# Top-k binary mask of row softmaxes, routed through a top-2 MoE

A Trainium2 kernel in raw Bass, and a series of changes to it. Each change is traced through the code, then its result is given.

For each batch the scalar and vector engines turn `v` into scaled row softmaxes, GpSimd fills the diagonal with `LOWEST`, and a threshold search finds a 0/1 mask of `K_TOP` entries, with an exact bitwise search in `general_mask` behind it. Partition sums of the counts go through the tensor engine into `total`, a column of the PSUM tensor `pm`, which also holds `scores`, the transposed masks and the transposed routing weights. The transposed mask `maskT` feeds the router matmuls against `g_parts` and the expert matmuls against weights split into fp16 pairs `w1_hi` and `w1_lo`, scaled by powers of two that `descale` undoes. While batch `b` runs its expert layers, the search for batch `b + 1` is interleaved on the tensor, scalar and vector engines. Explicit semaphores order every handover, with targets computed from the batch, slot, bank and search step.

## The inputs

The reference program's inputs, by name, type and shape:

~~~text
x: float32 [4, 1024, 1024]
fside_BxSx1_0: float32 [4, 1024, 1]
cond_2048: float32 [4, 1024]
L0_ffn_G: float32 [1024, 8]
L0_ffn_gate_w: float32 [8, 128, 1024]
L0_ffn_up_w: float32 [8, 128, 1024]
L0_ffn_down_w: float32 [8, 1024, 128]
L0_ffn_lora_A: float32 [8, 16, 1024]
L0_ffn_lora_B: float32 [8, 1024, 16]
~~~

## The kernel

This version passes the check below.

~~~python
from contextlib import ExitStack
import concourse.bass as bass
from concourse import mybir
ALU = mybir.AluOpType
ACT = mybir.ActivationFunctionType
AX = mybir.AxisListType
F32 = mybir.dt.float32
F16 = mybir.dt.float16
BF16 = mybir.dt.bfloat16
I32 = mybir.dt.int32
U32 = mybir.dt.uint32
P = 128
K_TOP = 10240
SEARCH_STEPS = 10
DVE_COLS = 3072
GUESS = 7.17
SLOPE = 1.3 / 1.92
FLT_TINY = 2.0 ** -100
LOWEST = -3.4028234663852886e38
W_LIFT = 2.0 ** 14
TO_POWER = 2.0 ** 23 + 1.0
ROUTE_LIFT = 2.0 ** 12
def build(nc, x, side, cond, G, gate_w, up_w, down_w, lora_A, lora_B, out):
    B, S, H = x.shape
    E, F, _ = gate_w.shape
    R = lora_A.shape[1]
    C = S // P
    HT = H // P
    NJ = 2 * E + 1
    LORA = 2 * E
    NK = E + 1
    HALVES = 2
    TOK = S // HALVES
    CH = C // HALVES
    SLOTS = HALVES * NK
    N2 = H // TOK
    OUTS = C * N2
    PARTS = 3
    NV = C * S
    ACT_COLS = NV - DVE_COLS
    STEPS = SEARCH_STEPS
    ALONE = 5
    SUMS = STEPS + 2
    assert F == P and E * R == P and E == 8 and TOK == 512 and C == 8 and N2 == 2
    SLOT_SCALE = {1: (0, 1), 2: (2, 3), 3: (4, 5), 4: (6, 7)}
    SLOT_STEP = {5: 1, 6: 2, 7: 3, 8: 4}
    BANK_STEP = {0: 5, 1: 6, 2: 7, 3: 8, 4: 9, 5: 10}
    MASK_BANK, CHECK_BANK = 6, 7
    with ExitStack() as ctx:
        def sb(name, shape, dt):
            return ctx.enter_context(nc.sbuf_tensor(name, shape, dt))
        def ps(name, shape, dt=F32):
            return ctx.enter_context(nc.psum_tensor(name, shape, dt))
        def sem(name):
            return ctx.enter_context(nc.semaphore(name))
        w1_hi = sb("w1_hi", [P, HT, NJ, P], F16)
        w1_lo = sb("w1_lo", [P, HT, NJ, P], F16)
        g_parts = sb("g_parts", [P, HT, PARTS, E], BF16)
        wd = sb("wd", [P, NK, H], F32)
        maskT = sb("maskT", [P, HT, S], F16)
        mask = sb("mask", [P, NV], F16)
        v = sb("v", [P, C, S], F32)
        gated = sb("gated", [P, NK, TOK], F32)
        t_row = sb("t_row", [P, S], F32)
        stage = sb("stage", [P, 2, H], F32)
        act_out = sb("act_out", [P, 2, TOK], F32)
        ones = sb("ones", [P, P], F32)
        neg_half = sb("neg_half", [P, P], F32)
        ident = sb("ident", [P, P], F16)
        pick = sb("pick", [PARTS * E, NK, P], F16)
        wT = sb("wT", [PARTS * E, TOK], F16)
        w_parts = sb("w_parts", [P, C, PARTS, E], F16)
        small = sb("small", [P, 112], F32)
        v_flat = v[:, :, :].rearrange("p c s -> p (c s)")
        w_stage = maskT[:, :, :].rearrange("p a b -> p (a b)").bitcast(F32).rearrange(
            "p (n k) -> p n k", n=4)
        gated_flat = gated[:, :, :].rearrange("p a b -> p (a b)").bitcast(F16)
        half_hi = [gated_flat[:, i * H:(i + 1) * H] for i in range(2)]
        half_lo = [gated_flat[:, (2 + i) * H:(3 + i) * H] for i in range(2)]
        stage_flat = stage[:, :, :].rearrange("p a b -> p (a b)")
        ident32 = stage_flat[:, 0:P]
        g_raw = stage_flat[:, P:P + HT * E].rearrange("p (a e) -> p a e", a=HT)
        g_rest = stage_flat[:, 2 * P:2 * P + HT * E].rearrange("p (a e) -> p a e", a=HT)
        rt = act_out[:, :, :].rearrange("p a b -> p (a b)")
        def rt_part(i, dt=F32):
            return rt[:, i * C * E:(i + 1) * C * E].bitcast(dt).rearrange("p (c e) -> p c e", c=C)
        logits, top8, prob, onehot, rest = (rt_part(i) for i in (0, 1, 3, 4, 5))
        top_at = rt_part(2, U32)
        cells = [0]
        def cell(n=1):
            cells[0] += n
            assert cells[0] <= 112
            return small[:, cells[0] - n:cells[0]]
        descale = cell(NJ + 1)
        expert_no = cell(E)
        neg_max, row_sum, coef, side_t = cell(C), cell(C), cell(C), cell(C)
        z_route = cell(C)
        dve_cnt, act_cnt = cell(), cell()
        lo_pair, hi_pair, now_pair = cell(2), cell(2), cell(2)
        miss_pos, miss_neg = cell(2), cell(2)
        gap, width, t_sum, miss_all = cell(), cell(), cell(), cell()
        w_sum, w_c, w_d, w_scale = cell(2), cell(2), cell(2), cell(2)
        bit, code, cand, flip, keep = cell(), cell(), cell(), cell(), cell()
        part_cnt, all_cnt, eq_cnt, quota, carry, gt_all = (cell() for _ in range(6))
        neg_ones = cell()
        pg = ps("pg", [P, 2, TOK])
        pu = ps("pu", [P, 2, TOK])
        po = ps("po", [P, N2, TOK])
        pwb = ps("pwb", [P, TOK])
        pm = ps("pm", [P, TOK])
        scores = pm[:, 0:C * PARTS * E].rearrange("p (c k e) -> p c e k", c=C, k=PARTS)
        total = pm[:, 200:201]
        wT_ps = pm[0:PARTS * E, TOK // 2:TOK].bitcast(F16)
        turn_ps = pm[:, :].bitcast(F16).rearrange("p (t k) -> p t k", t=HT)
        w_banks = [b.bitcast(F16).rearrange("p (t k) -> p t k", t=HT)
                   for b in (pg[:, 0, :], pg[:, 1, :], pu[:, 0, :], pu[:, 1, :])]
        down_bank = po[:, :, :].rearrange("p a b -> p (a b)").rearrange("p (t k) -> p t k", t=HT)
        x_landed = [sem(f"x_landed{c}") for c in range(C)]
        t_landed, side_landed, g_landed = sem("t_landed"), sem("side_landed"), sem("g_landed")
        w_landed = [sem(f"w_landed{i}") for i in range(3)]
        consts_ready = sem("consts_ready")
        w_summed, w_scaled, hi_cut, w_cut = (sem(n) for n in ("w_summed", "w_scaled", "hi_cut", "w_cut"))
        w_turned, down_turned, w_stored = sem("w_turned"), sem("down_turned"), sem("w_stored")
        g_cut = sem("g_cut")
        max_ready, exp_done, v_scaled, diag_done = (
            sem(n) for n in ("max_ready", "exp_done", "v_scaled", "diag_done"))
        threshold_ready, dve_counted, act_counted, summed = (
            sem(n) for n in ("threshold_ready", "dve_counted", "act_counted", "summed"))
        mask_ready, mask_turned, maskT_ready = (sem(n) for n in ("mask_ready", "mask_turned", "maskT_ready"))
        scores_ready, logits_ready, probs_ready, route_ready, route_turned, route_stored = (
            sem(n) for n in ("scores_ready", "logits_ready", "probs_ready", "route_ready",
                             "route_turned", "route_stored"))
        gate_up_done, act_done, route_spread, gated_ready = (
            sem(n) for n in ("gate_up_done", "act_done", "route_spread", "gated_ready"))
        down_done, out_added = sem("down_done"), sem("out_added")
        residual_landed = [sem(f"residual_landed{i}") for i in range(2)]
        out_stored = [sem(f"out_stored{i}") for i in range(2)]
        x_rows = x.rearrange("b (p c) h -> b p c h", c=C)
        out_rows = out.rearrange("b (p c) h -> b p c h", c=C)
        side_rows = side.rearrange("b (p c) o -> b p (c o)", c=C)
        down_rows = down_w.rearrange("e (t p) f -> e p t f", p=P)
        lora_B_rows = lora_B.rearrange("e (t p) r -> p t e r", p=P)
        lora_A_rows = lora_A.rearrange("e r h -> (e r) h")
        def load_batch(q, n):
            q.dma_start(side_t, side_rows[n]).then_inc(side_landed, 16)
            q.dma_start(t_row[:, :], cond_rows(n)).then_inc(t_landed, 16)
            for c in range(C):
                q.dma_start(v[:, c, :], x_rows[n][:, c, :]).then_inc(x_landed[c], 16)
        def cond_rows(n):
            return cond[n].partition_broadcast(P)
        def act_counts(n, k):
            first = STEPS - ALONE
            if isinstance(n, int) and n == 0:
                return k - ALONE
            return first + STEPS * (n - 1) + k
        block = ctx.enter_context(nc.Block())
        @block.sync
        def _(sp):
            sp.dma_start(g_raw, G.rearrange("(t p) e -> p t e", p=P)).then_inc(g_landed, 16)
            def load_weights(e, lora):
                sp.wait_ge(w_cut, 2 * e)
                if lora:
                    sp.dma_start(w_stage[:, 0, :], lora_A_rows).then_inc(w_landed[0], 16)
                else:
                    sp.dma_start(w_stage[:, 0, :], gate_w[e]).then_inc(w_landed[0], 16)
                    sp.dma_start(w_stage[:, 1, :], up_w[e]).then_inc(w_landed[1], 16)
                sp.wait_ge(down_turned, e)
                tile = w_stage[:, 2, :]
                if lora:
                    for t in range(HT):
                        sp.dma_start(tile[:, t * P:(t + 1) * P].rearrange("p (e r) -> p e r", e=E),
                                     lora_B_rows[:, t]).then_inc(w_landed[2], 16)
                else:
                    sp.dma_start(tile.rearrange("p (t f) -> p t f", t=HT),
                                 down_rows[e]).then_inc(w_landed[2], 16)
            with sp.Fori(0, E) as e:
                load_weights(e, False)
            load_weights(E, True)
            sp.wait_ge(down_turned, NK)
            sp.wait_ge(g_cut, 1)
            def body(b):
                def load_residual(i):
                    sp.dma_start(stage[:, i % 2, :], x_rows[b][:, i, :]).then_inc(
                        residual_landed[i % 2], 16)
                for i in range(2):
                    sp.wait_ge(out_stored[i], 64 * b)
                    load_residual(i)
                for i in range(C):
                    sp.wait_ge(out_added, OUTS * b + N2 * (i + 1))
                    sp.dma_start(out_rows[b][:, i, :], stage[:, i % 2, :]).then_inc(
                        out_stored[i % 2], 16)
                    if i + 2 < C:
                        sp.wait_ge(out_stored[i % 2], 64 * b + 16 * (i // 2 + 1))
                        load_residual(i + 2)
            with sp.Fori(0, B) as b:
                body(b)
            for i in range(2):
                sp.wait_ge(out_stored[i], 64 * B)
        @block.gpsimd
        def _(pool):
            load_batch(pool, 0)
            nc.gpsimd.memset(ones[:, :], 1.0)
            nc.gpsimd.memset(neg_half[:, :], -0.5)
            nc.gpsimd.memset(ident[:, :], 0.0)
            nc.gpsimd.memset(neg_ones, -1.0)
            nc.gpsimd.memset(ident32, 0.0)
            nc.gpsimd.memset(pick[:, :, :], 0.0)
            nc.gpsimd.iota(expert_no.bitcast(I32), pattern=[[1, E]], base=0, channel_multiplier=0)
            pool.drain()
            for eye in (ident[:, :], ident32):
                nc.gpsimd.affine_select(out=eye, in_=eye, compare_op=ALU.not_equal, fill=1.0, base=0,
                                        pattern=[[-1, P]], channel_multiplier=1)
            for part in range(PARTS):
                eng = pick[:, 0:E, :]
                nc.gpsimd.affine_select(out=eng, in_=eng, compare_op=ALU.not_equal,
                                        fill=1.0 / ROUTE_LIFT, base=-part * E,
                                        pattern=[[-1, E], [0, P]], channel_multiplier=1)
                eng = pick[:, E, :].rearrange("p (e r) -> p e r", e=E)
                nc.gpsimd.affine_select(out=eng, in_=eng, compare_op=ALU.not_equal,
                                        fill=1.0 / ROUTE_LIFT, base=-part * E,
                                        pattern=[[-1, E], [0, R]], channel_multiplier=1)
                pool.drain()
            nc.gpsimd.tensor_copy(expert_no, expert_no.bitcast(I32))
            pool.drain()
            pool.sem_inc(consts_ready, 1)
            pool.wait_ge(g_landed, 16)
            rest_of = g_raw
            for part in range(PARTS):
                nc.gpsimd.tensor_copy(g_parts[:, :, part, :], rest_of)
                pool.drain()
                if part < PARTS - 1:
                    nc.gpsimd.tensor_tensor(g_rest, rest_of, g_parts[:, :, part, :], ALU.subtract)
                    pool.drain()
                    rest_of = g_rest
            pool.sem_inc(g_cut, 1)
            def diagonal(n):
                for c in range(C):
                    pool.wait_ge(v_scaled, C * n + c + 1)
                    nc.gpsimd.affine_select(out=v[:, c, :], in_=v[:, c, :], compare_op=ALU.not_equal,
                                            fill=LOWEST, base=c, pattern=[[-1, S]],
                                            channel_multiplier=C).then_inc(diag_done, 1)
            def one_bit(a, c_, d_):
                nc.gpsimd.tensor_scalar(c_, a, TO_POWER, 1.0, ALU.mult, ALU.mult)
                pool.drain()
                nc.gpsimd.tensor_tensor(d_, c_, a, ALU.subtract)
                pool.drain()
                nc.gpsimd.tensor_tensor(a, c_, d_, ALU.subtract)
                pool.drain()
            def cut(e, i):
                s, c_, d_, sc = (a[:, i:i + 1] for a in (w_sum, w_c, w_d, w_scale))
                pool.wait_ge(consts_ready, 1)
                pool.wait_ge(w_summed, 2 * e + i + 1)
                nc.gpsimd.tensor_scalar(s, s, FLT_TINY, 1.0 / W_LIFT, ALU.max, ALU.mult)
                pool.drain()
                one_bit(s, c_, d_)
                nc.gpsimd.tensor_tensor(sc, s, neg_ones, ALU.pow)
                pool.drain()
                one_bit(sc, c_, d_)
                nc.gpsimd.tensor_copy(descale[:, bass.ds(2 * e + i, 1)], s)
                pool.drain()
                pool.sem_inc(w_scaled, 1)
            def low(e, i):
                pool.wait_ge(consts_ready, 1)
                pool.wait_ge(hi_cut, 2 * e + i + 1)
                nc.gpsimd.tensor_scalar(w_stage[:, i, :], w_stage[:, i, :], w_scale[:, i:i + 1], 1.0,
                                        ALU.mult, ALU.mult)
                pool.drain()
                nc.gpsimd.tensor_tensor(half_lo[i], w_stage[:, i, :], half_hi[i],
                                        ALU.subtract).then_inc(w_cut, 1)
            def cut_weights(e, n_tiles):
                for i in range(n_tiles):
                    cut(e, i)
                for i in range(n_tiles):
                    if i == 0:
                        pool.wait_ge(w_turned, 4 * e)
                    low(e, i)
            with pool.Fori(0, E // 2) as e:
                cut_weights(e, 2)
            diagonal(0)
            with pool.Fori(E // 2, E) as e:
                cut_weights(e, 2)
            cut_weights(E, 1)
            with pool.Fori(1, B) as n:
                pool.wait_ge(consts_ready, 1)
                pool.wait_ge(mask_ready, n)
                load_batch(pool, n)
                diagonal(n)
        @block.tensor
        def _(pe):
            pe.wait_ge(consts_ready, 1)
            def sum_partitions(n, k, shared):
                pe.wait_ge(dve_counted, SUMS * n + k + 1)
                if shared:
                    pe.wait_ge(act_counted, act_counts(n, k))
                last = pe.matmul(total, ones[:, :], dve_cnt, start=True, stop=not shared)
                if shared:
                    last = pe.matmul(total, neg_half[:, :], act_cnt, start=False, stop=True)
                last.then_inc(summed, 1)
            def turn_weights(e, n_tiles):
                pe.wait_ge(w_stored, 5 * e)
                for i in range(n_tiles):
                    pe.wait_ge(hi_cut, 2 * e + i + 1)
                    for t in range(HT):
                        last = pe.transpose(w_banks[2 * i][:, t, :],
                                            half_hi[i][:, t * P:(t + 1) * P], ident[:, :])
                    last.then_inc(w_turned, 1)
                    pe.wait_ge(w_cut, 2 * e + i + 1)
                    for t in range(HT):
                        last = pe.transpose(w_banks[2 * i + 1][:, t, :],
                                            half_lo[i][:, t * P:(t + 1) * P], ident[:, :])
                    last.then_inc(w_turned, 1)
            def turn_down(e, landed):
                pe.wait_ge(w_landed[2], landed)
                for t in range(HT):
                    last = pe.transpose(down_bank[:, t, :], w_stage[:, 2, t * P:(t + 1) * P], ident32)
                last.then_inc(down_turned, 1)
            def turn_mask(n, c):
                pe.wait_ge(mask_ready, n + 1)
                pe.wait_ge(maskT_ready, C * n + c)
                for t in range(HT):
                    last = pe.transpose(turn_ps[:, t, :],
                                        mask[:, c * S + t * P:c * S + (t + 1) * P], ident[:, :])
                last.then_inc(mask_turned, 1)
            with pe.Fori(0, E // 2) as e:
                turn_weights(e, 2)
                turn_down(e, 16 * (e + 1))
            sum_partitions(0, 0, False)
            with pe.Fori(E // 2, E) as e:
                turn_weights(e, 2)
                turn_down(e, 16 * (e + 1))
                sum_partitions(0, e - (E // 2 - 1), False)
            turn_weights(E, 1)
            turn_down(E, 16 * (E + HT))
            sum_partitions(0, ALONE, False)
            for k in range(ALONE + 1, STEPS + 1):
                sum_partitions(0, k, True)
            sum_partitions(0, STEPS + 1, False)
            for c in range(C):
                turn_mask(0, c)
            pe.wait_ge(g_cut, 1)
            def body(b, more):
                pe.wait_ge(maskT_ready, C * (b + 1))
                if more:
                    sum_partitions(b + 1, 0, False)
                for c in range(C):
                    for t in range(HT):
                        last = pe.matmul(pm[:, c * PARTS * E:(c + 1) * PARTS * E],
                                         maskT[:, t, c * P:(c + 1) * P],
                                         g_parts[:, t, :, :].rearrange("p k e -> p (k e)"),
                                         start=(t == 0), stop=(t == HT - 1))
                last.then_inc(scores_ready, 1)
                def first_layer(tile, bank, half):
                    for t in range(HT):
                        for w in (w1_hi, w1_lo):
                            last = pe.matmul(bank, w[:, t, tile, :],
                                             maskT[:, t, half * TOK:(half + 1) * TOK],
                                             start=(t == 0 and w is w1_hi),
                                             stop=(t == HT - 1 and w is w1_lo))
                    return last
                def spread_route(half, k):
                    pe.wait_ge(route_stored, HALVES * b + half + 1)
                    pe.wait_ge(gated_ready, SLOTS * b + NK * half + k)
                    pe.matmul(pwb[:, :], pick[:, k, :], wT[:, :], start=True,
                              stop=True).then_inc(route_spread, 1)
                for half in range(HALVES):
                    for s in range(NK):
                        slot = NK * half + s
                        pe.wait_ge(gated_ready, SLOTS * b + max(slot - 1, 0))
                        last = first_layer(2 * s, pg[:, slot % 2, :], half)
                        if s == E:
                            last.then_inc(gate_up_done, 1)
                        if s >= 1:
                            spread_route(half, s - 1)
                        if more and half == 0 and s - 1 in SLOT_STEP:
                            sum_partitions(b + 1, SLOT_STEP[s - 1], True)
                        if s < E:
                            first_layer(2 * s + 1, pu[:, slot % 2, :], half).then_inc(gate_up_done, 1)
                        if s == 0:
                            pe.wait_ge(route_ready, b + 1)
                            if more and half == 1:
                                pe.wait_ge(mask_ready, b + 2)
                            for c in range(CH):
                                last = pe.transpose(
                                    wT_ps[:, c * P:(c + 1) * P],
                                    w_parts[:, half * CH + c, :, :].rearrange("p k e -> p (k e)"),
                                    ident[:, :])
                            last.then_inc(route_turned, 1)
                    spread_route(half, E)
                    for c in range(CH):
                        for n in range(N2):
                            bank = CH * N2 * half + N2 * c + n
                            pe.wait_ge(out_added, OUTS * b + max(bank - 1, 0))
                            for k in range(NK):
                                if c == 0 and n == 0 and k in (0, NK - 2, NK - 1):
                                    pe.wait_ge(gated_ready, SLOTS * b + NK * half + max(k + 1, NK - 2))
                                last = pe.matmul(po[:, n, :], gated[:, k, c * P:(c + 1) * P],
                                                 wd[:, k, n * TOK:(n + 1) * TOK],
                                                 start=(k == 0), stop=(k == NK - 1))
                            last.then_inc(down_done, 1)
                            if not more:
                                continue
                            if half == 0:
                                k_at = bank - 1
                                if k_at == -1:
                                    sum_partitions(b + 1, max(SLOT_STEP.values()), True)
                                elif k_at in BANK_STEP:
                                    sum_partitions(b + 1, BANK_STEP[k_at], True)
                                elif k_at == MASK_BANK:
                                    sum_partitions(b + 1, STEPS + 1, False)
                            else:
                                turn_mask(b + 1, bank - CH * N2)
            with pe.Fori(0, B - 1) as b:
                body(b, True)
            body(B - 1, False)
        @block.scalar
        def _(act):
            def exponentials(n):
                for c in range(C):
                    act.wait_ge(max_ready, 2 * n + c // CH + 1)
                    nc.scalar.activation(v[:, c, :], v[:, c, :], ACT.Exp, bias=neg_max[:, c:c + 1],
                                         accum_out=row_sum[:, c:c + 1]).then_inc(exp_done, 1)
            def count(n, k):
                act.wait_ge(diag_done, C * (n + 1))
                act.wait_ge(threshold_ready, act_threshold(n, k))
                nc.scalar.activation(mask[:, DVE_COLS:NV], v_flat[:, DVE_COLS:NV], ACT.Sign,
                                     bias=now_pair[:, 0:1], scale=-1.0,
                                     accum_out=act_cnt).then_inc(act_counted, 1)
            def act_threshold(n, k):
                return STEPS * n + k
            def store_mask(n, c):
                act.wait_ge(mask_turned, C * n + c + 1)
                nc.scalar.copy(maskT[:, :, c * P:(c + 1) * P], turn_ps).then_inc(maskT_ready, 1)
            def cut_high(e, n_tiles):
                for i in range(n_tiles):
                    act.wait_ge(w_landed[i], 16 * (e + 1))
                    if i == 0:
                        act.wait_ge(w_turned, 4 * e)
                    nc.scalar.activation(half_hi[i], w_stage[:, i, :], ACT.Abs,
                                         accum_out=w_sum[:, i:i + 1]).then_inc(w_summed, 1)
                for i in range(n_tiles):
                    act.wait_ge(w_scaled, 2 * e + i + 1)
                    nc.scalar.activation(half_hi[i], w_stage[:, i, :], ACT.Copy,
                                         scale=w_scale[:, i:i + 1]).then_inc(hi_cut, 1)
            def store_weights(e, n_tiles):
                for i in range(n_tiles):
                    for j, w in enumerate((w1_hi, w1_lo)):
                        act.wait_ge(w_turned, 4 * e + 2 * i + j + 1)
                        nc.scalar.copy(w[:, :, bass.ds(2 * e + i, 1), :].rearrange("p t o k -> p t (o k)"),
                                       w_banks[2 * i + j]).then_inc(w_stored, 1)
                act.wait_ge(down_turned, e + 1)
                nc.scalar.copy(wd[:, bass.ds(e, 1), :].rearrange("p o h -> p (o h)"),
                               po[:, :, :].rearrange("p a b -> p (a b)")).then_inc(w_stored, 1)
            with act.Fori(0, E // 4) as e:
                cut_high(e, 2)
                store_weights(e, 2)
            exponentials(0)
            with act.Fori(E // 4, E) as e:
                cut_high(e, 2)
                store_weights(e, 2)
            cut_high(E, 1)
            store_weights(E, 1)
            for k in range(ALONE + 1, STEPS + 1):
                count(0, k)
            for c in range(C):
                store_mask(0, c)
            def body(b, more):
                if more:
                    exponentials(b + 1)
                act.wait_ge(logits_ready, b + 1)
                nc.scalar.activation(prob, logits, ACT.Exp).then_inc(probs_ready, 1)
                for half in range(HALVES):
                    for s in range(NK):
                        slot = NK * half + s
                        if slot == 0:
                            act.wait_ge(route_ready, b + 1)
                        act.wait_ge(gate_up_done, SLOTS * b + slot + 1)
                        act.wait_ge(gated_ready, SLOTS * b + max(slot - 1, 0))
                        nc.scalar.activation(act_out[:, slot % 2, :], pg[:, slot % 2, :],
                                             ACT.Silu if s < E else ACT.Copy,
                                             scale=descale[:, 2 * s:2 * s + 1]).then_inc(act_done, 1)
                        if s == 0:
                            act.wait_ge(route_turned, HALVES * b + half + 1)
                            nc.scalar.copy(wT[:, :], wT_ps).then_inc(route_stored, 1)
                        if more and half == 0 and s in SLOT_STEP:
                            count(b + 1, SLOT_STEP[s])
                    if more and half == 0:
                        for bank in BANK_STEP:
                            count(b + 1, BANK_STEP[bank])
                    if more and half == 1:
                        for c in range(C):
                            store_mask(b + 1, c)
            with act.Fori(0, B - 1) as b:
                body(b, True)
            body(B - 1, False)
        @block.vector
        def _(dve):
            V = nc.vector
            V.memset(bit, 0.0)
            dve.wait_ge(consts_ready, 1)
            def maxima(n):
                for c in range(C):
                    dve.wait_ge(x_landed[c], 16 * (n + 1))
                    last = V.tensor_reduce(neg_max[:, c:c + 1], v[:, c, :], AX.X, ALU.max, negate=True)
                    if c % CH == CH - 1:
                        last.then_inc(max_ready, 1)
            def side_sum(n):
                dve.wait_ge(side_landed, 16 * (n + 1))
                dve.wait_ge(t_landed, 16 * (n + 1))
                V.tensor_reduce(dve_cnt, side_t, AX.X, ALU.add,
                                apply_absolute_value=True).then_inc(dve_counted, 1)
                V.tensor_reduce(t_sum, t_row[:, :], AX.X, ALU.add, apply_absolute_value=True)
            def coefficients(n):
                dve.wait_ge(exp_done, C * (n + 1))
                V.reciprocal(coef, row_sum)
                dve.drain()
                V.scalar_tensor_tensor(coef, coef, 1.0 / float(S) ** 0.5, side_t, ALU.mult, ALU.mult)
                dve.drain()
            def scale(n, c):
                V.scalar_tensor_tensor(v[:, c, :], v[:, c, :], coef[:, c:c + 1], t_row[:, :],
                                       ALU.mult, ALU.mult).then_inc(v_scaled, 1)
            def first_threshold(n):
                dve.wait_ge(summed, SUMS * n + 1)
                now = now_pair[:, 0:1]
                V.scalar_tensor_tensor(now, total, GUESS / (float(S) ** 3.5), t_sum,
                                       ALU.mult, ALU.mult)
                V.memset(lo_pair[:, 0:1], 0.0)
                V.memset(lo_pair[:, 1:2], 3.0 * K_TOP)
                V.memset(hi_pair[:, 1:2], -float(K_TOP))
                dve.drain()
                V.tensor_scalar(hi_pair[:, 0:1], now, 8.0, None, ALU.mult)
            def next_threshold(n, k, shared):
                dve.wait_ge(summed, SUMS * n + k + 1)
                now, miss = now_pair[:, 0:1], now_pair[:, 1:2]
                V.tensor_scalar(miss, total, (P * ACT_COLS / 2 if shared else 0) - float(K_TOP), None,
                                ALU.add)
                dve.drain()
                for flag, op in ((miss_pos, ALU.is_ge), (miss_neg, ALU.is_lt)):
                    V.tensor_scalar(flag.bitcast(I32), miss.to_broadcast([P, 2]), 0.0, None, op)
                dve.drain()
                V.copy_predicated(lo_pair, miss_pos.bitcast(I32), now_pair)
                V.copy_predicated(hi_pair, miss_neg.bitcast(I32), now_pair)
                dve.drain()
                if k == 1:
                    V.tensor_scalar(gap, miss, SLOPE / K_TOP, -0.4, ALU.mult, ALU.max)
                    V.tensor_scalar(width, miss_pos[:, 0:1].bitcast(I32), 0.002, -0.001,
                                    ALU.mult, ALU.add)
                    dve.drain()
                    V.scalar_tensor_tensor(gap, gap, 1.0, width, ALU.min, ALU.add)
                    dve.drain()
                    V.scalar_tensor_tensor(now, gap, now, now, ALU.mult, ALU.add)
                else:
                    V.tensor_tensor(gap, lo_pair[:, 1:2], hi_pair[:, 1:2], ALU.subtract)
                    V.tensor_tensor(width, hi_pair[:, 0:1], lo_pair[:, 0:1], ALU.subtract)
                    dve.drain()
                    V.reciprocal(gap, gap)
                    dve.drain()
                    V.tensor_tensor(gap, gap, lo_pair[:, 1:2], ALU.mult)
                    dve.drain()
                    V.scalar_tensor_tensor(now, gap, width, lo_pair[:, 0:1], ALU.mult, ALU.add)
            def step(n, k, shared, before_shared):
                if k == 1:
                    first_threshold(n)
                else:
                    next_threshold(n, k - 1, before_shared)
                dve.drain()
                dve.sem_inc(threshold_ready, 1)
                if k == 1:
                    dve.wait_ge(diag_done, C * (n + 1))
                cols = DVE_COLS if shared else NV
                V.tensor_scalar(mask[:, 0:cols], v_flat[:, 0:cols], now_pair[:, 0:1], None,
                                ALU.is_ge, ALU.add, accum_out=dve_cnt).then_inc(dve_counted, 1)
            def make_mask(n):
                next_threshold(n, STEPS, True)
                dve.drain()
                V.tensor_scalar(mask[:, :], v_flat, lo_pair[:, 0:1], None,
                                ALU.is_ge, ALU.add, accum_out=dve_cnt).then_inc(dve_counted, 1)
            def spread(cnt, table):
                for q in range(4):
                    V.tensor_copy(table[0:32, P + 32 * q:P + 32 * (q + 1)],
                                  cnt[32 * q:32 * (q + 1), :].to_broadcast([32, 32]))
                dve.drain()
                V.transpose(table[0:32, 0:P], table[0:32, P:2 * P])
                dve.drain()
                for q in range(1, 4):
                    V.tensor_copy(table[32 * q:32 * (q + 1), 0:P], table[0:32, 0:P])
                dve.drain()
            def general_mask(n):
                table = t_row
                as_int = lambda a: a.bitcast(I32)
                V.memset(as_int(bit), -2 ** 31)
                V.memset(as_int(code), 0)
                dve.drain()
                with dve.Fori(0, 32):
                    V.tensor_tensor(as_int(cand), as_int(code), as_int(bit), ALU.bitwise_or)
                    dve.drain()
                    V.tensor_scalar(as_int(flip), as_int(cand), 31, -1, ALU.arith_shift_right,
                                    ALU.bitwise_xor)
                    dve.drain()
                    V.tensor_scalar(as_int(flip), as_int(flip), -2 ** 31, None, ALU.bitwise_or)
                    dve.drain()
                    V.tensor_tensor(as_int(cand), as_int(cand), as_int(flip), ALU.bitwise_xor)
                    dve.drain()
                    V.tensor_scalar(mask[:, :], v_flat, cand, None, ALU.is_ge, ALU.add,
                                    accum_out=part_cnt)
                    dve.drain()
                    spread(part_cnt, table)
                    V.tensor_reduce(all_cnt, table[:, 0:P], AX.X, ALU.add)
                    dve.drain()
                    V.tensor_scalar(as_int(keep), all_cnt, float(K_TOP), -1.0, ALU.is_ge, ALU.mult)
                    dve.drain()
                    V.tensor_tensor(as_int(keep), as_int(keep), as_int(bit), ALU.bitwise_and)
                    dve.drain()
                    V.tensor_tensor(as_int(code), as_int(code), as_int(keep), ALU.bitwise_or)
                    V.tensor_scalar(bit.bitcast(U32), bit.bitcast(U32), 1, None,
                                    ALU.logical_shift_right)
                    dve.drain()
                V.tensor_scalar(as_int(flip), as_int(code), 31, -1, ALU.arith_shift_right,
                                ALU.bitwise_xor)
                dve.drain()
                V.tensor_scalar(as_int(flip), as_int(flip), -2 ** 31, None, ALU.bitwise_or)
                dve.drain()
                V.tensor_tensor(as_int(cand), as_int(code), as_int(flip), ALU.bitwise_xor)
                dve.drain()
                V.tensor_scalar(mask[:, :], v_flat, cand, None, ALU.is_gt, ALU.add, accum_out=part_cnt)
                dve.drain()
                spread(part_cnt, table)
                V.tensor_reduce(gt_all, table[:, 0:P], AX.X, ALU.add)
                V.tensor_scalar(mask[:, :], v_flat, cand, None, ALU.is_equal, ALU.add,
                                accum_out=eq_cnt)
                dve.drain()
                spread(eq_cnt, table)
                V.tensor_tensor_scan(table[:, P:2 * P], table[:, 0:P], table[:, 0:P], 0.0,
                                     ALU.add, ALU.max)
                dve.drain()
                V.tensor_tensor(table[:, 0:P], table[:, P:2 * P], ident[:, :], ALU.mult)
                dve.drain()
                V.tensor_reduce(quota, table[:, 0:P], AX.X, ALU.add)
                dve.drain()
                V.tensor_tensor(quota, eq_cnt, quota, ALU.subtract)
                dve.drain()
                V.tensor_tensor(quota, quota, gt_all, ALU.subtract)
                dve.drain()
                V.tensor_scalar(quota, quota, float(K_TOP), None, ALU.add)
                V.memset(carry, 0.0)
                dve.drain()
                for c in range(C):
                    tie = mask[:, c * S:(c + 1) * S]
                    V.tensor_tensor_scan(table[:, :], tie, tie, carry, ALU.add, ALU.max)
                    dve.drain()
                    V.tensor_copy(carry, table[:, S - 1:S])
                    V.scalar_tensor_tensor(tie, table[:, :], quota, tie, ALU.is_le, ALU.mult)
                    dve.drain()
                    V.scalar_tensor_tensor(tie, v[:, c, :], cand, tie, ALU.is_gt, ALU.add)
                    dve.drain()
            def check_mask(n):
                dve.wait_ge(summed, SUMS * n + STEPS + 2)
                V.tensor_scalar(miss_all, total, -float(K_TOP), None, ALU.add)
                dve.drain()
                missed = dve.value_load(miss_all[0:1, :].bitcast(I32))
                with dve.If(missed != 0):
                    general_mask(n)
                dve.drain()
                dve.sem_inc(mask_ready, 1)
            maxima(0)
            side_sum(0)
            coefficients(0)
            for c in range(C):
                scale(0, c)
            for k in range(1, STEPS + 1):
                step(0, k, k > ALONE, k - 1 > ALONE)
            make_mask(0)
            check_mask(0)
            def route(b):
                dve.wait_ge(scores_ready, b + 1)
                V.tensor_reduce(logits, scores, AX.X, ALU.add)
                dve.drain()
                for c in range(C):
                    V.max(top8[:, c, :], logits[:, c, :])
                dve.drain()
                for c in range(C):
                    V.max_index(top_at[:, c, :], top8[:, c, :], logits[:, c, :])
                dve.drain()
                V.tensor_tensor(logits, logits, top8[:, :, 0:1].to_broadcast([P, C, E]),
                                ALU.subtract).then_inc(logits_ready, 1)
                number = expert_no.unsqueeze(1).to_broadcast([P, C, E])
                V.tensor_tensor(onehot, number, top_at[:, :, 0:1].to_broadcast([P, C, E]), ALU.is_equal)
                V.tensor_tensor(rest, number, top_at[:, :, 1:2].to_broadcast([P, C, E]), ALU.is_equal)
                dve.drain()
                V.tensor_tensor(onehot, onehot, rest, ALU.add)
                dve.wait_ge(probs_ready, b + 1)
                V.tensor_reduce(z_route, prob, AX.X, ALU.add)
                dve.drain()
                V.reciprocal(z_route, z_route)
                V.scalar_tensor_tensor(rest, prob, ROUTE_LIFT, onehot, ALU.mult, ALU.mult)
                dve.drain()
                V.tensor_tensor(rest, rest, z_route.unsqueeze(2).to_broadcast([P, C, E]), ALU.mult)
                dve.drain()
                for part in range(PARTS):
                    last = V.tensor_copy(w_parts[:, :, part, :], rest)
                    if part < PARTS - 1:
                        dve.drain()
                        V.tensor_tensor(rest, rest, w_parts[:, :, part, :], ALU.subtract)
                        dve.drain()
                last.then_inc(route_ready, 1)
            def gate(b, half, s):
                slot = NK * half + s
                h_act = act_out[:, slot % 2, :]
                dve.wait_ge(act_done, SLOTS * b + slot + 1)
                if s < E:
                    V.scalar_tensor_tensor(h_act, pu[:, slot % 2, :], descale[:, 2 * s + 1:2 * s + 2],
                                           h_act, ALU.mult, ALU.mult)
                    dve.drain()
                dve.wait_ge(route_spread, SLOTS * b + slot + 1)
                V.tensor_tensor(gated[:, s, :], h_act, pwb[:, :], ALU.mult).then_inc(gated_ready, 1)
            def add_output(b, bank):
                tile, n = bank // N2, bank % N2
                dve.wait_ge(down_done, OUTS * b + bank + 1)
                if n == 0:
                    dve.wait_ge(residual_landed[tile % 2], 64 * b + 16 * (tile // 2 + 1))
                part = stage[:, tile % 2, n * TOK:(n + 1) * TOK]
                V.tensor_tensor(part, po[:, n, :], part, ALU.add).then_inc(out_added, 1)
            def body(b, more):
                if more:
                    side_sum(b + 1)
                    maxima(b + 1)
                route(b)
                for half in range(HALVES):
                    for s in range(NK):
                        if more and half == 0:
                            if s == min(SLOT_SCALE):
                                coefficients(b + 1)
                            for c in SLOT_SCALE.get(s, ()):
                                scale(b + 1, c)
                        if s >= 1:
                            gate(b, half, s - 1)
                        if more and half == 0 and s in SLOT_STEP:
                            step(b + 1, SLOT_STEP[s], True, True)
                    gate(b, half, E)
                    for j in range(CH * N2):
                        if more and half == 0:
                            if j in BANK_STEP:
                                step(b + 1, BANK_STEP[j], True, True)
                            if j == MASK_BANK:
                                make_mask(b + 1)
                            if j == CHECK_BANK:
                                add_output(b, j)
                                check_mask(b + 1)
                                continue
                        add_output(b, CH * N2 * half + j)
            with dve.Fori(0, B - 1) as b:
                body(b, True)
            body(B - 1, False)
_INS = ['x', 'fside_BxSx1_0', 'cond_2048', 'L0_ffn_G', 'L0_ffn_gate_w', 'L0_ffn_up_w',
        'L0_ffn_down_w', 'L0_ffn_lora_A', 'L0_ffn_lora_B']
_OUTS = [((4, 1024, 1024), 'float32')]
def kernel(**inputs):
    import numpy as _np
    import concourse.bacc as _bacc
    from concourse import mybir as _mybir
    from concourse.bass_utils import run_bass_kernel_spmd as _run
    nc = _bacc.Bacc("TRN2", target_bir_lowering=False, num_devices=1)
    arrays, args = {}, []
    for name in _INS:
        a = _np.ascontiguousarray(inputs[name])
        arrays[f"in_{name}_dram"] = a
        args.append(nc.dram_tensor(f"in_{name}_dram", a.shape, _mybir.dt.from_np(a.dtype),
                                   kind="ExternalInput").ap())
    for i, (shape, dtype) in enumerate(_OUTS):
        dt = _mybir.dt.from_np(_np.dtype(dtype))
        args.append(nc.dram_tensor(f"out_{i}_dram", shape, dt, kind="ExternalOutput").ap())
    build(nc, *args)
    r = _run(nc, [arrays], core_ids=[0])
    return r.results[0]["out_0_dram"]
~~~

## The check

Each version is built for the chip and then run in the instruction-level simulator with its race detector on. The run must end, and the outputs must be finite and agree with the reference within bounds. A version can fail by a data race (a PSUM bank conflict among them), a semaphore race, a deadlock, NaN or inf, wrong values, a read of memory that it has not written, or a refusal by the build. The simulator fills memory that was never written with NaN and refuses most reads of bytes that still belong to an earlier tile.

## Change 1, to the kernel above

~~~diff
--- before.py
+++ after.py
@@ -16,7 +16,7 @@
 GUESS = 7.17
 SLOPE = 1.3 / 1.92
 FLT_TINY = 2.0 ** -100
-LOWEST = -3.4028234663852886e38
+LOWEST_BITS = -8388609
 W_LIFT = 2.0 ** 14
 TO_POWER = 2.0 ** 23 + 1.0
 ROUTE_LIFT = 2.0 ** 12
@@ -102,7 +102,7 @@
         w_sum, w_c, w_d, w_scale = cell(2), cell(2), cell(2), cell(2)
         bit, code, cand, flip, keep = cell(), cell(), cell(), cell(), cell()
         part_cnt, all_cnt, eq_cnt, quota, carry, gt_all = (cell() for _ in range(6))
-        neg_ones = cell()
+        neg_ones, tiny = cell(), cell()
         pg = ps("pg", [P, 2, TOK])
         pu = ps("pu", [P, 2, TOK])
         po = ps("po", [P, N2, TOK])
@@ -126,7 +126,8 @@
             sem(n) for n in ("max_ready", "exp_done", "v_scaled", "diag_done"))
         threshold_ready, dve_counted, act_counted, summed = (
             sem(n) for n in ("threshold_ready", "dve_counted", "act_counted", "summed"))
-        mask_ready, mask_turned, maskT_ready = (sem(n) for n in ("mask_ready", "mask_turned", "maskT_ready"))
+        mask_ready, v_free, v_whole, mask_turned, maskT_ready = (
+            sem(n) for n in ("mask_ready", "v_free", "v_whole", "mask_turned", "maskT_ready"))
         scores_ready, logits_ready, probs_ready, route_ready, route_turned, route_stored = (
             sem(n) for n in ("scores_ready", "logits_ready", "probs_ready", "route_ready",
                              "route_turned", "route_stored"))
@@ -203,6 +204,7 @@
             nc.gpsimd.memset(neg_half[:, :], -0.5)
             nc.gpsimd.memset(ident[:, :], 0.0)
             nc.gpsimd.memset(neg_ones, -1.0)
+            nc.gpsimd.memset(tiny, FLT_TINY)
             nc.gpsimd.memset(ident32, 0.0)
             nc.gpsimd.memset(pick[:, :, :], 0.0)
             nc.gpsimd.iota(expert_no.bitcast(I32), pattern=[[1, E]], base=0, channel_multiplier=0)
@@ -233,12 +235,17 @@
                     pool.drain()
                     rest_of = g_rest
             pool.sem_inc(g_cut, 1)
+            lowest_reg = pool.alloc_register("lowest")
+            pool.reg_mov(lowest_reg, LOWEST_BITS)
+            lowest = pool.snap(lowest_reg)
             def diagonal(n):
-                for c in range(C):
-                    pool.wait_ge(v_scaled, C * n + c + 1)
-                    nc.gpsimd.affine_select(out=v[:, c, :], in_=v[:, c, :], compare_op=ALU.not_equal,
-                                            fill=LOWEST, base=c, pattern=[[-1, S]],
-                                            channel_multiplier=C).then_inc(diag_done, 1)
+                pool.wait_ge(v_scaled, C * (n + 1))
+                pool.sem_inc(v_whole, 1)
+                own = bass.AP(v, 0,
+                              [[C * S, P], [S + 1, C], [C, P]])
+                nc.gpsimd.affine_select(out=own, in_=own, compare_op=ALU.not_equal, fill=lowest,
+                                        base=0, pattern=[[0, C], [-1, P]],
+                                        channel_multiplier=1).then_inc(diag_done, 1)
             def one_bit(a, c_, d_):
                 nc.gpsimd.tensor_scalar(c_, a, TO_POWER, 1.0, ALU.mult, ALU.mult)
                 pool.drain()
@@ -248,9 +255,10 @@
                 pool.drain()
             def cut(e, i):
                 s, c_, d_, sc = (a[:, i:i + 1] for a in (w_sum, w_c, w_d, w_scale))
-                pool.wait_ge(consts_ready, 1)
                 pool.wait_ge(w_summed, 2 * e + i + 1)
-                nc.gpsimd.tensor_scalar(s, s, FLT_TINY, 1.0 / W_LIFT, ALU.max, ALU.mult)
+                nc.gpsimd.tensor_tensor(s, s, tiny, ALU.add)
+                pool.drain()
+                nc.gpsimd.tensor_scalar(s, s, 1.0 / W_LIFT, 1.0, ALU.mult, ALU.mult)
                 pool.drain()
                 one_bit(s, c_, d_)
                 nc.gpsimd.tensor_tensor(sc, s, neg_ones, ALU.pow)
@@ -281,8 +289,8 @@
                 cut_weights(e, 2)
             cut_weights(E, 1)
             with pool.Fori(1, B) as n:
-                pool.wait_ge(consts_ready, 1)
                 pool.wait_ge(mask_ready, n)
+                pool.sem_inc(v_free, 1)
                 load_batch(pool, n)
                 diagonal(n)
         @block.tensor
@@ -420,7 +428,7 @@
                     nc.scalar.activation(v[:, c, :], v[:, c, :], ACT.Exp, bias=neg_max[:, c:c + 1],
                                          accum_out=row_sum[:, c:c + 1]).then_inc(exp_done, 1)
             def count(n, k):
-                act.wait_ge(diag_done, C * (n + 1))
+                act.wait_ge(diag_done, n + 1)
                 act.wait_ge(threshold_ready, act_threshold(n, k))
                 nc.scalar.activation(mask[:, DVE_COLS:NV], v_flat[:, DVE_COLS:NV], ACT.Sign,
                                      bias=now_pair[:, 0:1], scale=-1.0,
@@ -439,8 +447,7 @@
                                          accum_out=w_sum[:, i:i + 1]).then_inc(w_summed, 1)
                 for i in range(n_tiles):
                     act.wait_ge(w_scaled, 2 * e + i + 1)
-                    nc.scalar.activation(half_hi[i], w_stage[:, i, :], ACT.Copy,
-                                         scale=w_scale[:, i:i + 1]).then_inc(hi_cut, 1)
+                    nc.scalar.copy(half_hi[i], w_stage[:, i, :]).then_inc(hi_cut, 1)
             def store_weights(e, n_tiles):
                 for i in range(n_tiles):
                     for j, w in enumerate((w1_hi, w1_lo)):
@@ -565,7 +572,7 @@
                 dve.drain()
                 dve.sem_inc(threshold_ready, 1)
                 if k == 1:
-                    dve.wait_ge(diag_done, C * (n + 1))
+                    dve.wait_ge(diag_done, n + 1)
                 cols = DVE_COLS if shared else NV
                 V.tensor_scalar(mask[:, 0:cols], v_flat[:, 0:cols], now_pair[:, 0:1], None,
                                 ALU.is_ge, ALU.add, accum_out=dve_cnt).then_inc(dve_counted, 1)
~~~

The change replaces `diagonal`'s eight `affine_select` calls with one over `own`, filled from register `lowest`, lowers the `diag_done` targets, adds `v_free`, `v_whole` and `tiny`, drops `consts_ready` waits, and copies `half_hi` unscaled. Two things are to be checked: whether `own` and `lowest` fill exactly the diagonal of `v` before any reader passes `diag_done`, and whether `half_hi` plus `half_lo`, times `descale`, still gives the weights accurately.

`bass.AP(v, 0, ...)` puts element (c, j) of partition p at 1025c + 8j, which is `v[p, c, 8j + c]`; the largest offset is 7175 + 1016 = 8191, inside the 8192-element row. Pattern `[[0, C], [-1, P]]` tests p - j, so the fill lands at column 8p + c, the diagonal of row 8p + c. -8388609 is 0xFF7FFFFF, the fp32 pattern of `LOWEST`. The call waits for all 8 `v_scaled` increments of the batch and adds one to `diag_done`; `count` and `step` both wait for `n + 1`, so each follows the fill.

`low` scales `w_stage` only after `hi_cut`, so `half_hi` holds fp16(w), and `half_lo` is the scaled weight minus that stored value. Their sum is the scaled weight within one fp16 rounding of `half_lo`. Where a row's absolute sum is under 2^14 the scale is at least 1 and, while `half_lo` is a normal fp16 number, the error is within 2^-11 of the scaled weight. `descale` is the scale's power-of-two inverse. `tiny` keeps sums positive and is set before the start-up drains, as is `neg_ones`; the dropped waits stood behind their own increment.

Verdict: it passes the check.

Result: the version passed the check.

## Change 2, on top of change 1

~~~diff
--- before.py
+++ after.py
@@ -265,14 +265,10 @@
                 pool.drain()
                 one_bit(sc, c_, d_)
                 nc.gpsimd.tensor_copy(descale[:, bass.ds(2 * e + i, 1)], s)
-                pool.drain()
-                pool.sem_inc(w_scaled, 1)
+                nc.gpsimd.tensor_scalar(w_stage[:, i, :], w_stage[:, i, :], sc, 1.0,
+                                        ALU.mult, ALU.mult).then_inc(w_scaled, 1)
             def low(e, i):
-                pool.wait_ge(consts_ready, 1)
                 pool.wait_ge(hi_cut, 2 * e + i + 1)
-                nc.gpsimd.tensor_scalar(w_stage[:, i, :], w_stage[:, i, :], w_scale[:, i:i + 1], 1.0,
-                                        ALU.mult, ALU.mult)
-                pool.drain()
                 nc.gpsimd.tensor_tensor(half_lo[i], w_stage[:, i, :], half_hi[i],
                                         ALU.subtract).then_inc(w_cut, 1)
             def cut_weights(e, n_tiles):
~~~

The change moves the scaling of `w_stage` from `low` into `cut`, where it increments `w_scaled`, and removes the drains and the `consts_ready` wait around it. Two things are to be checked: whether the `descale` copy is complete before its readers run without the removed drain, and whether the scaled `w_stage[:, i, :]` is complete before the `half_hi` copy and the subtraction in `low` read it.

After the `descale` copy the GpSimd queue holds `tensor_scalar(w_stage[:, i, :], ...)`, which carries `.then_inc(w_scaled, 1)`. The Trainium skill's "GPSIMD Engine Reference" states that each core starts its next instruction when its share of the last is finished, and that an instruction completes when all eight cores are done. The increment therefore covers the copy too. ACT passes `act.wait_ge(w_scaled, 2 * e + i + 1)` for all 8 * 2 + 1 = 17 cuts before its `body` reads `descale`, and the vector engine's `gate` reads it behind `act_done` from that body.

`sc` is finished by the drain that ends `one_bit(sc, c_, d_)`, and the `ACT.Abs` pass over `w_stage` by the `w_summed` wait. `nc.scalar.copy(half_hi[i], w_stage[:, i, :])` runs behind `w_scaled`, so it rounds the complete scaled weight. `low` waits for `hi_cut` at `2 * e + i + 1`, which that copy raises. The scaling and `half_hi` are both complete at the subtraction, and `half_lo` gets the exact remainder to round.

Verdict: it passes the check.

Result: the version passed the check.

## Change 3, to the kernel above

~~~diff
--- before.py
+++ after.py
@@ -420,7 +420,7 @@
                     nc.scalar.activation(v[:, c, :], v[:, c, :], ACT.Exp, bias=neg_max[:, c:c + 1],
                                          accum_out=row_sum[:, c:c + 1]).then_inc(exp_done, 1)
             def count(n, k):
-                act.wait_ge(diag_done, C * (n + 1))
+                act.wait_ge(diag_done, n + 1)
                 act.wait_ge(threshold_ready, act_threshold(n, k))
                 nc.scalar.activation(mask[:, DVE_COLS:NV], v_flat[:, DVE_COLS:NV], ACT.Sign,
                                      bias=now_pair[:, 0:1], scale=-1.0,
~~~

The change lowers the `diag_done` target in the scalar engine's `count` from `C * (n + 1)` to `n + 1`, leaving `diagonal` and the vector engine's wait as they were. Two things are to be checked: whether the `threshold_ready` wait orders `count` after the writes of `now_pair` and the scaling of `v`, and whether all of batch `n`'s `affine_select` writes to `v` are complete before `count` reads `v_flat`.

For batch 1 the vector queue runs `scale(1, c)` in slots 1 to 4, then `step(1, 1, True, True)` in slot 5. That step writes `now_pair` in `first_threshold`, drains, and raises `threshold_ready` to 11. `count(1, 1)` waits for `STEPS * n + k` = 11, so `now_pair` and all eight scaled chunks are complete when it starts. The first place holds.

`diagonal` raises `diag_done` once per chunk, 8 per batch, so batch 0 leaves it at 8 and batch 1 ends at 16. `count(1, 1)` now asks for 2, which batch 0 already met. The vector engine does wait for `C * (n + 1)` = 16, but after `dve.sem_inc(threshold_ready, 1)`, so the value 11 carries nothing about GpSimd's fills. ACT then reads `v_flat[:, DVE_COLS:NV]`, columns 3072 to 8191, which are chunks 3 to 7, while `affine_select` may still be rewriting `v[:, 3, :]` and the chunks after it. The read and those writes are unordered, and an unfilled diagonal can enter `act_cnt`.

Verdict: it fails with a data race.

Result: the version failed with a data race.

~~~text
RaceCondition: Single-core race (core 0)
READ(v) without proper synchronization with prior op WRITE(v) which is Pool instruction #245, but this READ is only synchronized with Pool instructions through #231.
Prior Instruction I-532 :  PL TensorScalarAffineSelect out=[dt.float32@v_set+3072:[[8192, 128], [1, 1024]]] in=[R[Pool_val_-8388609_533], dt.float32@v_set+3072:[[8192, 128], [1, 1024]]] base=3 pattern=[[-1, 1024]] channel_multiplier=8 compare_op=AluOpType.not_equal fill_value=nan  update:S[diag_done]++1
[cut]
~~~
